# A change to a kernel

A Trainium2 kernel in raw Bass. Each change is traced through the code before it is run; then its result is given, and at the end why.

## The inputs

From the reference program:

~~~python
kernel_name = 'mk_conv_attn_hybrid_d2_conv_nchw512_r4_4c7895'
~~~

The reference program's inputs, by name, type and shape:

~~~text
x: float32 [4, 128, 16, 16]
L0_conv_wq: float32 [16, 128]
L0_conv_bq: float32 [16]
L0_conv_wk: float32 [16, 128]
L0_conv_bk: float32 [16]
L0_conv_wv: float32 [128, 128]
L0_conv_bv: float32 [128]
L0_conv_gamma: float32 [1]
L1_attn_Wk: float32 [128, 128]
L1_attn_Wq: float32 [128, 128]
L1_attn_Wv: float32 [128, 128]
L1_ffn_gate_w: float32 [8, 128]
L1_ffn_w1: float32 [8, 512, 128]
L1_ffn_b1: float32 [8, 512]
L1_ffn_w2: float32 [8, 128, 512]
L1_ffn_b2: float32 [8, 128]
~~~

## The kernel

This version passes the check below. Parts that the changes do not touch are left out, as marked.

~~~python
import numpy as np
import concourse.bass as bass
from concourse import mybir
from concourse.alu_op_type import AluOpType as ALU
from contextlib import ExitStack
B, C, H, W = 4, 128, 16, 16
TOK = H * W
T = B * TOK
HALF = T // 2
NHALF = T // HALF
C8 = C // 8
QK = 2 * C8
HEADS, DK = 8, 16
E, HID = 8, 512
MT = HID // 128
K2N = 2
K8 = W // K2N
WQ, W4 = 4, 4
TILES = HALF // 128
# ... lines 20 to 25 stand in the diff
    ACT = mybir.ActivationFunctionType
    AX = mybir.AxisListType
    comb_rows_dram = nc.dram_tensor("comb_rows", (NHALF, E, HALF), f32, kind="Internal").ap()
    with ExitStack() as ctx:
        def sb(name, shape, dt=f32):
            return ctx.enter_context(nc.sbuf_tensor(name, shape, dt))
        def sem(name):
            return ctx.enter_context(nc.semaphore(name))
        cst = sb("cst", [128, CONSTS])
        ident, avg, cen = cst[:, ID0:ID0 + 128], cst[:, AVG0:AVG0 + 128], cst[:, CEN0:CEN0 + 128]
        ones_par = cst[:, ONE0:ONE0 + 64].rearrange("p (g c) -> p g c", g=2)
        row16 = cst[:, ROW0:ROW0 + 1]
        index = cst[:, INDEX0:INDEX0 + E]
        convw_sb = sb("convw_sb", [128, QK + C])
        convb_sb = sb("convb_sb", [96 + C8, 1])
        bv_sb = sb("bv_sb", [128, C])
        gamma_sb = sb("gamma_sb", [128, 1])
        attw_sb = sb("attw_sb", [128, 5 * 128])
# ... lines 44 to 50 stand in the diff
        x_sb = sb("x_sb", [128, T])
        t1 = sb("t1", [128, T])
        t2 = x_sb
        xn = sb("xn", [128, T])
        dev = sb("dev", [128, T])
        sq = sb("sq", [128, T])
        table = sb("table", [1, 1])
        room = sb("room", [128, 8192])
        combB = room[:, 0:4096].rearrange("p (e t) -> p e t", e=E)
        G = room[:, 4096:4096 + GR * HALF].rearrange("p (g t) -> p g t", g=GR)
        part = room[:, 6144:7168].rearrange("p (s t) -> p s t", s=2)
        A = room[:, 0:2048].rearrange("p (k w v) -> p w k v", k=K8, w=W)
        S = room[:, 2048:4096].rearrange("p (q w k v) -> p q w k v", q=WQ, w=W4, k=K8)
# ... lines 64 to 66 left out
        nv, ny = (sb(n, [128, 2, TILES]) for n in ("nv", "ny"))
        half_power, euler = (sb(n, [128, TILES]) for n in ("half_power", "euler"))
        cmax = sb("cmax", [128, WQ, W4 * K8])
        csum = sb("csum", [128, WQ, W4, K8])
        crcp = sb("crcp", [128, WQ, W4, K8])
        g_top = sb("g_top", [128, TILES, 8])
        g_at = sb("g_at", [128, TILES, 8], mybir.dt.uint32)
        g_oh1 = sb("g_oh1", [128, TILES, E])
        g_oh2 = sb("g_oh2", [128, TILES, E])
        g_gap, g_exp, g_sum, g_rcp = (sb(n, [128, TILES]) for n in ("g_gap", "g_exp", "g_sum", "g_rcp"))
        comb = sb("comb", [128, NHALF, TILES, E])
        combT = room[0:E, 7168:8192]
# ... lines 79 to 97 stand in the diff
        convb_in, bv_in, czero, tzero = sem("convb_in"), sem("bv_in"), sem("czero"), sem("tzero")
        convw_in, attw_in, cst_in = sem("convw_in"), sem("attw_in"), sem("cst_in")
        w1_in, w2_in = [sem(f"w1_in{e}") for e in range(E)], [sem(f"w2_in{s}") for s in range(2)]
        w1h_ready, w1l_ready = sem("w1h_ready"), sem("w1l_ready")
        proj_done, cq_ready, ck_ready = sem("proj_done"), sem("cq_ready"), sem("ck_ready")
        vT_done, vT_ready, energy_done = sem("vT_done"), sem("vT_ready"), sem("energy_done")
        cmax_ready, shifted, exp_ready = sem("cmax_ready"), sem("shifted"), sem("exp_ready")
        csum_ready, crcp_ready, A_ready = sem("csum_ready"), sem("crcp_ready"), sem("A_ready")
        conv_done, t1_ready = sem("conv_done"), sem("t1_ready")
        table_loaded = sem("table_loaded")
        centered, dev_ready, sq_ready = sem("centered"), sem("dev_ready"), sem("sq_ready")
        var_done, spread_done, rstd_ready, xn_ready = sem("var_done"), sem("spread_done"), sem("rstd_ready"), sem("xn_ready")
        qkv_done, act_kq_ready, dve_kq_ready = sem("qkv_done"), sem("act_kq_ready"), sem("dve_kq_ready")
        v_done, v_ready, vzero = sem("v_done"), sem("v_ready"), sem("vzero")
        raw_done, max_ready = sem("raw_done"), sem("max_ready")
        nmT_done, nmT_ready = sem("nmT_done"), sem("nmT_ready")
        score_done, prob_ready, paired, pv_done = sem("score_done"), sem("prob_ready"), sem("paired"), sem("pv_done")
        sums_done = sem("sums_done")
        rcp_ready, att_ready, t2_ready = sem("rcp_ready"), sem("att_ready"), sem("t2_ready")
        logits_done, x2h_ready, x2l_ready = sem("logits_done"), sem("x2h_ready"), sem("x2l_ready")
        gstep, gap_ready, gexp_ready, comb_ready = sem("gstep"), sem("gap_ready"), sem("gexp_ready"), sem("comb_ready")
        onehot_ready, gsum_ready, grcp_ready = sem("onehot_ready"), sem("gsum_ready"), sem("grcp_ready")
# ... lines 120 to 126 stand in the diff
        def cols(p):
            return slice(p * HALF, (p + 1) * HALF)
        RAW_BANKS = [(4, 5), (6, 7)]
        SCORE_BANKS = [[(0, 1), (2, 3)], [(0, 1), (4, 5)], [(2, 3), (0, 1)], [(4, 5), (2, 3)]] + 4 * [[(4, 5), (6, 7)]]
        PV_BANK = [6, 0, 4, 4]
        SUM_BANK = [7, 1, 5, 5]
# ... lines 133 to 141 stand in the diff
        FIRST_KQ, SECOND_KQ = (6, 7, 4, 1), ((3, 0), (2, 0), (1, 0), (3, TOK))
        KQ_BANK = (4, 5, 6, 7)
        V_BANK = [1, 4]
        WARM_BANK = [3, 4, 0, 1]
# ... lines 146 to 162 stand in the diff
        def paired_by(u, s):
            return 2 * sum(PAIRED[:u]) + s + 1
        def raw_slot(n):
            r = n - RAW0
# ... lines 167 to 173 stand in the diff
        def _(sp):
            for p in range(NHALF):
                sp.dma_start(x_sb[:, cols(p)], x_in[:, cols(p)]).then_inc(x_in_s[p], 16)
            sp.dma_start(cst[:, :], consts).then_inc(cst_in, 16)
            sp.dma_start(attw_sb[:, :], attw).then_inc(attw_in, 16)
            for e in range(2):
                sp.dma_start(w1raw[e][:, :], w1[:, e * HID:(e + 1) * HID]).then_inc(w1_in[e], 16)
            sp.dma_start(gate_sb[:, :], gate).then_inc(cst_in, 16)
            sp.dma_start(b2_sb[:, :], b2).then_inc(cst_in, 16)
            sp.dma_start(b1_sb[:, :], b1).then_inc(cst_in, 16)
# ... lines 184 to 193 left out
            for e in range(2, E):
                sp.dma_start(w1raw[e][:, :], w1[:, e * HID:(e + 1) * HID]).then_inc(w1_in[e], 16)
            for n in range(2):
                half = slice(n * E // 2, (n + 1) * E // 2)
                sp.dma_start(w2_sb[:, half, :], w2[:, half, :]).then_inc(w2_in[n], 16)
            for p in range(NHALF):
                comb_everywhere(p, 0)
                comb_everywhere(p, 1)
            for p in range(NHALF):
                sp.wait_ge(acc_done, E * (p + 1))
                sp.dma_start(out[:, cols(p)], t2[:, cols(p)]).then_inc(out_sent, 16)
            sp.wait_ge(out_sent, 16 * NHALF)
        @block.gpsimd
        def _(pool):
# ... lines 208 to 215 stand in the diff
                nc.gpsimd.tensor_tensor(a, a, crcp[:, q].unsqueeze(3).broadcast_to([128, W4, K8, W]), ALU.mult)\
                    .then_inc(A_ready, 1)
            def low_weights(e):
                pool.wait_ge(w1h_ready, e + 1)
# ... lines 220 to 226 stand in the diff
                j = slice(2 * s, 2 * s + 2)
# ... lines 228 to 235 stand in the diff
                    pool.wait_ge(acc_done, k)
                nc.gpsimd.tensor_tensor(t2[:, cols(p)], t2[:, cols(p)], part[:, s, :], ALU.add).then_inc(acc_done, 1)
            def rstd(n):
                pool.wait_ge(nv_ready, n + 1)
                if n >= 2:
                    pool.wait_ge(spread_done, n - 1)
                k = len(norm_tiles(n))
                nc.gpsimd.tensor_tensor(ny[:, n % 2, 0:k], nv[:, n % 2, 0:k], half_power[:, 0:k], ALU.pow)\
                    .then_inc(rstd_ready, 1)
            def gate_exp(p):
# ... lines 246 to 258 left out
            rstd(4)
            for n in range(STEPS):
                for p in range(NHALF):
                    if n == GATING[p] + G_EXP:
                        gate_exp(p)
                if n == NORM + 2:
                    rstd(5)
                if n in SCORES:
                    for s in range(2):
# ... lines 268 to 276 stand in the diff
            act.dma_start(convw_sb[:, :], convw).then_inc(convw_in, 16)
            act.dma_start(convb_sb[:, :], convb).then_inc(convb_in, 16)
            act.dma_start(bv_sb[:, :], bv.partition_broadcast(128)).then_inc(bv_in, 16)
            act.dma_start(gamma_sb[:, :], gamma.partition_broadcast(128)).then_inc(bv_in, 16)
            act.wait_ge(tzero, 1)
            nc.scalar.activation(table[0:1, 0:1], table[0:1, 0:1], ACT.Exp).then_inc(table_loaded, 1)
            act.wait_ge(convb_in, 16)
            act.wait_ge(czero, 1)
            for p in range(NHALF):
# ... lines 286 to 289 left out
                nc.scalar.activation(ck[32:32 + C8, pair, :], PS[32:32 + C8, p, 0:TOK].rearrange("c (b n) -> c b n", b=2),
# ... lines 291 to 296 left out
            def norm_square(n):
                c = NORM_COLS[n]
                act.wait_ge(centered, n + 1)
                nc.scalar.activation(sq[:, c], PS[:, CEN_BANK[n], 0:c.stop - c.start], ACT.Square).then_inc(sq_ready, 1)
            def norm_dev(n):
                c = NORM_COLS[n]
                nc.scalar.activation(dev[:, c], PS[:, CEN_BANK[n], 0:c.stop - c.start], ACT.Copy).then_inc(dev_ready, 1)
            def high_weights(e):
                act.wait_ge(w1_in[e], 16)
# ... lines 306 to 317 stand in the diff
                    nc.scalar.activation(kT[g][:, c], src, ACT.Copy).then_inc(act_kq_ready, 1)
                else:
                    nc.scalar.activation(qT[g][:, c], src, ACT.Identity, bias=row16).then_inc(act_kq_ready, 1)
            def first_heads(n):
                act.wait_ge(qkv_done, n + 1)
                heads_out(n, PS[:, FIRST_KQ[n], 0:TOK], NORM_COLS[0])
            def second_heads(n):
                act.wait_ge(qkv_done, 4 + n + 1)
                bank, c = SECOND_KQ[n]
                heads_out(n, PS[:, bank, c:c + TOK], NORM_COLS[1])
            def other_heads(n):
                act.wait_ge(qkv_done, 8 + n + 1)
# ... lines 330 to 337 stand in the diff
                    nc.scalar.activation(dst[:, :, 48 * par:48 * par + DK], src[:, :, DK * par:DK * (par + 1)], ACT.Copy)\
                        .then_inc(v_ready, 1)
            def exps(u, s):
# ... lines 341 to 356 stand in the diff
            conv_exp(1)
            high_weights(0)
            high_weights(1)
            for q in range(2, WQ):
                conv_exp(q)
            for e in range(2, E):
                high_weights(e)
            for n in range(2):
                norm_square(n)
# ... lines 366 to 382 left out
            other_heads(0)
            load_table(ACT.Gelu)
            other_heads(1)
            for n in range(STEPS):
                if n in SCORES:
                    for s in range(2):
                        exps(SCORES[n], s)
                gelu(n)
                for h in HEADS_AT.get(n, ()):
# ... lines 392 to 398 stand in the diff
                if n == NORM:
                    norm_square(5)
                    norm_dev(5)
        @block.vector
        def _(dve):
            nc.vector.memset(table[0:1, 0:1], 0.0).then_inc(tzero, 1)
            dve.wait_ge(convb_in, 16)
            dve.wait_ge(czero, 1)
            for p in range(NHALF):
# ... lines 408 to 411 left out
                nc.vector.tensor_scalar(ck[0:C8, pair, :], PS[0:C8, p, 0:TOK].rearrange("c (b n) -> c b n", b=2),
# ... lines 413 to 418 left out
            def shift(q):
# ... lines 420 to 423 left out
                nc.vector.tensor_tensor(S[:, q].rearrange("p w k v -> p (w k) v"), e,
                                        cmax[:, q].unsqueeze(2).broadcast_to([128, W4 * K8, W]),
                                        ALU.subtract).then_inc(shifted, 1)
# ... lines 427 to 444 left out
            def conv_add(n):
                c, b = NORM_COLS[n], NORM_COLS[n].start // TOK
                k = (c.stop - c.start) // TOK
# ... lines 448 to 450 left out
                nc.vector.scalar_tensor_tensor(
                    t1[:, c].rearrange("p (b n) -> p b n", b=k), PS[:, 4 + b:4 + b + k, 0:TOK],
# ... lines 453 to 470 left out
                nc.vector.tensor_tensor(xn[:, c], dev[:, c], PS[:, VAR_BANK[n], 0:c.stop - c.start],
                                        ALU.mult).then_inc(xn_ready, 1)
            def heads_out(n):
                g = n // 2
                dve.wait_ge(qkv_done, n + 1)
                src, c = PS[:, FIRST_KQ[n], 0:TOK], NORM_COLS[0]
                if n % 2 == 0:
                    nc.vector.tensor_copy(kT[g][:, c], src).then_inc(dve_kq_ready, 1)
                else:
# ... lines 480 to 492 stand in the diff
                for g in range(2):
                    dve.wait_ge(nmT_done, 2 * b + g + 1)
                    nc.vector.tensor_tensor(kT[g][:, tok], kT[g][:, tok], PS[:, NMT_BANK[b][g], 0:TOK], ALU.add)\
                        .then_inc(nmT_ready, 1)
            def max_rows():
                for g in range(2):
                    dve.wait_ge(nmT_done, 4 + g + 1)
                    nc.vector.tensor_tensor(kT[g][:, cols(1)], kT[g][:, cols(1)], PS[:, 4 + g, :], ALU.add)\
                        .then_inc(nmT_ready, 1)
            def attend(b):
                tok = slice(b * TOK, (b + 1) * TOK)
                dve.wait_ge(sums_done, 2 * (b + 1))
                nc.vector.reciprocal(att[:, b % 2, :], PS[:, SUM_BANK[b], 0:TOK]).then_inc(rcp_ready, 1)
                dve.wait_ge(rcp_ready, b + 1)
                dve.wait_ge(pv_done, 2 * (b + 1))
                nc.vector.tensor_tensor(att[:, b % 2, :], PS[:, PV_BANK[b], 0:TOK], att[:, b % 2, :], ALU.mult)\
# ... lines 509 to 515 left out
            def low_x2(n):
                c = NORM_COLS[n]
                dve.wait_ge(x2h_ready, n - 2)
                nc.vector.tensor_tensor(x2l[:, c], xn[:, c], x2h[:, c].bitcast(f32), ALU.subtract)\
                    .then_inc(x2l_ready, 1)
            def spread(v):
                return v.unsqueeze(2).broadcast_to([128, TILES, E])
            def top_logits(p):
                dve.wait_ge(logits_done, p + 1)
                for t in range(TILES):
                    last = nc.vector.max(g_top[:, t, :], PS[:, GATE_BANK[p], t * E:(t + 1) * E])
                then(last)
            def top_experts(p):
                for t in range(TILES):
                    last = nc.vector.max_index(g_at[:, t, :], g_top[:, t, :], PS[:, GATE_BANK[p], t * E:(t + 1) * E])
                then(last)
                nc.vector.tensor_tensor(g_gap[:, :], g_top[:, :, 1], g_top[:, :, 0], ALU.subtract)\
                    .then_inc(gap_ready, 1)
                for k, onehot in enumerate((g_oh1, g_oh2)):
                    nc.vector.tensor_tensor(onehot[:, :, :], index.unsqueeze(1).broadcast_to([128, TILES, E]),
                                            spread(g_at[:, :, k]), ALU.is_equal).then_inc(onehot_ready, 1)
            def top_weights(p):
                dve.wait_ge(gexp_ready, p + 1)
                dve.wait_ge(onehot_ready, 2 * (p + 1))
                nc.vector.tensor_scalar(g_sum[:, :], g_exp[:, :], 1.0, None, ALU.add).then_inc(gsum_ready, 1)
                then(nc.vector.tensor_tensor(g_oh2[:, :, :], g_oh2[:, :, :], spread(g_exp[:, :]), ALU.mult))
                dve.wait_ge(gsum_ready, p + 1)
                nc.vector.reciprocal(g_rcp[:, :], g_sum[:, :]).then_inc(grcp_ready, 1)
                then(nc.vector.tensor_tensor(g_oh1[:, :, :], g_oh1[:, :, :], g_oh2[:, :, :], ALU.add))
                dve.wait_ge(grcp_ready, p + 1)
                nc.vector.tensor_tensor(comb[:, p], g_oh1[:, :, :], spread(g_rcp[:, :]), ALU.mult)\
                    .then_inc(comb_ready, 1)
# ... lines 548 to 557 stand in the diff
                if k >= 2:
                    dve.wait_ge(acc_done, k - 1)
                nc.vector.scalar_tensor_tensor(part[:, k % 2, :], PS[:, Y_BANK[k % 2], :], b2_sb[:, k % E:k % E + 1],
                                               combB[:, k % E, :], ALU.add, ALU.mult).then_inc(part_ready, 1)
            for n in range(3):
                conv_add(n)
            norm_variance(0)
            norm_variance(1)
            norm_out(0)
            norm_out(1)
            for n in range(2, 4):
                heads_out(n)
            dve.wait_ge(vzero, 2)
# ... lines 571 to 591 left out
            for n in range(STEPS):
                if raw_slot(n):
                    raw_max(*raw_slot(n))
                if n == RAW0 + RAW_STEPS:
                    max_rows()
                if n in ATTENDS:
                    attend(ATTENDS[n])
                if n == NORM + 2:
                    norm_variance(5)
                if n == NORM + 3:
                    norm_out(5)
                    high_x2(5)
                    low_x2(5)
# ... lines 605 to 611 stand in the diff
                    if g == G_LOGITS:
                        top_logits(p)
                    if g == G_ORDER:
                        top_experts(p)
                    if g == G_WEIGHTS:
                        top_weights(p)
                    if g == G_ROWS:
                        comb_rows(p)
            weigh(VISITS - 1)
            dve.wait_ge(part_ready, VISITS)
            dve.wait_ge(acc_done, VISITS - 1)
            nc.vector.tensor_tensor(t2[:, cols(1)], t2[:, cols(1)], part[:, (VISITS - 1) % 2, :], ALU.add).then_inc(acc_done, 1)
        @block.tensor
        def _(pe):
            mm = nc.tensor.matmul
            pe.wait_ge(convw_in, 16)
            for p in range(NHALF):
                pe.wait_ge(x_in_s[p], 16)
                x2 = x_sb[:, cols(p)].rearrange("c (b g n) -> c g b n", b=2, g=K2N)
                for g in range(K2N):
                    mm(PS[64 + 32 * g:64 + 32 * g + C8, p, :].rearrange("c (b w h) -> c b w h", b=2, w=W),
                       convw_sb[:, 0:C8], x_sb[:, cols(p)].rearrange("c (b h w) -> c b w h", b=2, h=H),
                       start=True, stop=True)
                for g in range(K2N):
                    last = mm(PS[32 * g:32 * g + C8, p, 0:TOK].rearrange("c (b n) -> c b n", b=2), convw_sb[:, C8:QK],
                              x2[:, g], start=True, stop=True)
                last.then_inc(proj_done, 1)
            def energy(q):
                if q == 0:
                    pe.wait_ge(cq_ready, 2 * NHALF)
                    pe.wait_ge(ck_ready, 2 * NHALF)
                for w in range(W4):
                    for b in range(B):
                        last = mm(PS[32 * b:32 * (b + 1), q, w * K8 * W:(w + 1) * K8 * W],
                                  cq[:, b, W4 * q + w, :, :].rearrange("c h k -> c (h k)"), ck[:, b, :],
                                  start=True, stop=True)
                last.then_inc(energy_done, 1)
            x_k = x_sb[:, :].rearrange("c (n k) -> c k n", k=K8)
            def conv_values(i):
                for k in range(4 * i, 4 * i + 4):
                    last = mm(PS[:, 4 + i, (k % 4) * C:(k % 4 + 1) * C], x_k[:, k, :], convw_sb[:, QK:QK + C],
                              start=True, stop=True)
                last.then_inc(vT_done, 1)
            def conv_apply(g):
# ... lines 656 to 658 left out
                for k in range(K8):
                    for b in range(B):
                        rows = slice(32 * b, 32 * (b + 1))
                        last = mm(PS[:, 4 + b, g * 128:(g + 1) * 128], vT[rows, k, :],
                                  A[rows, 8 * g:8 * (g + 1), k, :], start=(k == 0), stop=(k == K8 - 1))
                        if g and k == K8 - 1:
                            last.then_inc(conv_done, 1)
            def norm_center(n):
# ... lines 667 to 671 left out
                mm(PS[:, CEN_BANK[n], 0:c.stop - c.start], cen, (t1 if n < 3 else t2)[:, c], start=True, stop=True)\
                    .then_inc(centered, 1)
            def norm_var(n):
                pe.wait_ge(sq_ready, n + 1)
                for j, t in enumerate(norm_tiles(n)):
                    last = mm(PS[:, VAR_BANK[n], j:j + 1], sq[:, t * 128:(t + 1) * 128], avg[:, 0:1],
                              start=True, stop=True)
                last.then_inc(var_done, 1)
            def norm_spread(n):
                pe.wait_ge(rstd_ready, n + 1)
                for j in range(len(norm_tiles(n))):
                    last = nc.tensor.transpose(PS[:, VAR_BANK[n], j * 128:(j + 1) * 128],
                                               ny[:, n % 2, j:j + 1].broadcast_to([128, 128]), ident)
                last.then_inc(spread_done, 1)
            def project_first(n):
# ... lines 687 to 692 left out
                mm(PS[:, FIRST_KQ[n], 0:TOK], attw_sb[:, w * 128:(w + 1) * 128], xn[:, 0:TOK], start=True, stop=True)\
                    .then_inc(qkv_done, 1)
            def project_second(n):
# ... lines 696 to 703 left out
                mm(PS[:, bank, c:c + TOK], attw_sb[:, w * 128:(w + 1) * 128], xn[:, TOK:HALF], start=True, stop=True)\
                    .then_inc(qkv_done, 1)
            def project_other(n):
                w = 2 * (n % 2) + n // 2
                mm(PS[:, KQ_BANK[n], :], attw_sb[:, w * 128:(w + 1) * 128], xn[:, cols(1)], start=True, stop=True)\
                    .then_inc(qkv_done, 1)
            def project_half(n, i):
                w, c = 2 * (n % 2) + n // 2, HALF + i * TOK
                last = mm(PS[:, KQ_BANK[n], i * TOK:(i + 1) * TOK], attw_sb[:, w * 128:(w + 1) * 128],
                          xn[:, c:c + TOK], start=True, stop=True)
                if i:
                    last.then_inc(qkv_done, 1)
            def warm(stage, count, n=HID):
                pe.wait_ge(w1h_ready, 1)
                for _ in range(count):
                    mm(PS[:, WARM_BANK[stage], 0:n], w1h[0][:, 0:128], w1h[0][:, 0:n], start=True, stop=True)
            def project_v(p):
                pe.wait_ge(act_kq_ready, 7 if p else 5)
                for t in range(TILES):
                    last = mm(PS[:, V_BANK[p], t * 128:(t + 1) * 128],
                              xn[:, p * HALF + t * 128:p * HALF + (t + 1) * 128],
                              attw_sb[:, 512:640], start=True, stop=True)
                last.then_inc(v_done, 1)
            def head_rows(j):
                return slice(32 * j, 32 * j + 32)
            def raw_scores(t, s):
# ... lines 730 to 737 left out
                for g in range(2):
                    for a, bank in enumerate(RAW_BANKS[s]):
                        rows = head_rows(2 * s + a)
                        last = mm(PS[:, bank, g * TOK:(g + 1) * TOK], kT[g][rows, t * 128:(t + 1) * 128],
                                  qT[g][rows, b * TOK:(b + 1) * TOK], start=True, stop=True)
                last.then_inc(raw_done, 1)
            def raw_heads(t, g):
                if t == TILES and g == 0:
                    pe.wait_ge(act_kq_ready, 10)
                    pe.wait_ge(v_ready, 2 * NHALF)
                else:
                    pe.wait_ge(max_ready, 2 * t + g)
                b = t // 2
                for j in range(4):
                    last = mm(PS[:, 4 + j, 0:TOK], kT[g][head_rows(j), t * 128:(t + 1) * 128],
                              qT[g][head_rows(j), b * TOK:(b + 1) * TOK], start=True, stop=True)
                last.then_inc(raw_done, 1)
            def image_max_transpose(b):
                pe.wait_ge(max_ready, 4 * (b + 1))
                if b:
                    pe.wait_ge(prob_ready, 2)
# ... lines 759 to 771 stand in the diff
                if u == 0:
                    pe.wait_ge(v_ready, 2)
                    pe.wait_ge(xn_ready, 3)
                pe.wait_ge(nmT_ready, 2 * (b + 1))
                if u == 1 and s == 0:
                    pe.wait_ge(prob_ready, 1)
                if u == 1 and s == 1:
                    pe.wait_ge(max_ready, 4 * 2 - 1)
                if u == 2 and s == 0:
                    pe.wait_ge(prob_ready, 3)
                if u == 3 and s == 0:
                    pe.wait_ge(prob_ready, 5)
                tok = slice(b * TOK, (b + 1) * TOK)
                for mt in range(2):
                    m = slice(b * TOK + mt * 128, b * TOK + (mt + 1) * 128)
                    for a, bank in enumerate(SCORE_BANKS[u][s]):
                        rows = head_rows(2 * s + a)
                        last = mm(PS[:, bank, mt * TOK:(mt + 1) * TOK], qT[g][rows, m], kT[g][rows, tok],
                                  start=True, stop=True)
                last.then_inc(score_done, 1)
            def scores_of_four(u):
                b, g = u // 2, u % 2
                pe.wait_ge(nmT_ready, 6)
                pe.wait_ge(prob_ready, 2 * u)
                if u == 6:
                    pe.wait_ge(t2_ready, 3)
                tok = slice(b * TOK, (b + 1) * TOK)
                for mt in range(2):
                    m = slice(b * TOK + mt * 128, b * TOK + (mt + 1) * 128)
                    for j in range(4):
                        last = mm(PS[:, 4 + j, mt * TOK:(mt + 1) * TOK], qT[g][head_rows(j), m],
                                  kT[g][head_rows(j), tok], start=True, stop=True)
                        if mt and j % 2:
                            last.then_inc(score_done, 1)
            def values(u):
                b, g = u // 2, u % 2
                pe.wait_ge(prob_ready, 2 * u + 2)
                if u == 0:
                    pe.wait_ge(max_ready, 4 * 2)
                if g == 0 and b >= 2:
# ... lines 812 to 819 stand in the diff
                b, g = u // 2, u % 2
                pe.wait_ge(prob_ready, 2 * u + 2)
                if PAIRED[u]:
# ... lines 823 to 831 stand in the diff
            def logits(p):
                pe.wait_ge(xn_ready, 5 + p)
                for t in range(TILES):
                    last = mm(PS[:, GATE_BANK[p], t * E:(t + 1) * E], xn[:, p * HALF + t * 128:p * HALF + (t + 1) * 128],
                              gate_sb[:, :], start=True, stop=True)
                last.then_inc(logits_done, 1)
            def comb_rows(p):
                pe.wait_ge(comb_ready, p + 1)
                for t in range(TILES):
                    last = nc.tensor.transpose(PS[0:E, GATE_BANK[p], t * 128:(t + 1) * 128], comb[:, p, t, :], ident)
                last.then_inc(combT_done, 1)
            def up(n):
                e, p, m = n // MT % E, n // (MT * E), n % MT
                if m == 0 and p == 0:
                    pe.wait_ge(w1l_ready, e + 1)
                if n >= 2:
                    pe.wait_ge(gelu_done, n - 1)
                if n % (MT * E) == 0:
                    pe.wait_ge(x2h_ready, p + 2)
                o, ms = PS[:, U_BANK[n % 2], :], slice(m * 128, (m + 1) * 128)
                mm(o, w1h[e][:, ms], x2h[:, cols(p)], start=True, stop=False)
                mm(o, w1l[e][:, ms], x2h[:, cols(p)], start=False, stop=False)
                if n % (MT * E) == 0:
                    pe.wait_ge(x2l_ready, p + 2)
                mm(o, w1h[e][:, ms], x2l[:, cols(p)], start=False, stop=True).then_inc(up_done, 1)
            def down(n):
                k, m = n // MT, n % MT
                e = k % E
                if m == 0:
                    if k in (0, E // 2):
                        pe.wait_ge(w2_in[k // (E // 2)], 16)
                    if k >= 2:
                        pe.wait_ge(part_ready, k - 1)
                    if k == 1:
                        pe.wait_ge(combT_ready, 1)
                y, ms = PS[:, Y_BANK[k % 2], :], slice(m * 128, (m + 1) * 128)
                if n < SPLIT0:
                    pe.wait_ge(gelu_done, n + 1)
# ... lines 870 to 880 stand in the diff
            for i in range(2):
                conv_values(i)
            for g in range(2):
                conv_apply(g)
            pe.wait_ge(cst_in, 64)
            warm(0, 2)
            norm_center(0)
            norm_center(1)
            norm_var(0)
# ... lines 890 to 942 left out
            for n in range(STEPS):
# ... lines 944 to 947 left out
                if n in SCORES:
                    scores_of_four(SCORES[n])
# ... lines 950 to 954 left out
                for p in range(NHALF):
# ... lines 956 to 964 left out
                if n in ATTENDS:
                    for u in (2 * ATTENDS[n], 2 * ATTENDS[n] + 1):
# ... lines 967 to 972 left out
            for n in range(STEPS - LAGS[-1], STEPS):
                down(n)
def kernel(**inputs):
# ... lines 976 to 978 left out
    def by_parity(w):
        w = w.reshape(C, HEADS // 2, 2, DK).transpose(0, 2, 1, 3)
        return np.pad(w, ((0, 0), (0, 0), (0, 0), (0, 32 - DK))).reshape(C, 256)
# ... lines 982 to 984 left out
    consts[:, ONE0:ONE0 + DK] = 1.0
    consts[:, ONE0 + 32 + DK:ONE0 + 64] = 1.0
    consts[:, CEN0:CEN0 + 128] = np.eye(128) - 1.0 / C
    consts[:, ROW0] = np.arange(128) % 32 == DK
    consts[:, INDEX0:INDEX0 + E] = np.arange(E)
    arrays = {
        "x": a["x"].reshape(B, C, TOK).transpose(1, 0, 2).reshape(C, T),
        "convw": np.concatenate([a["L0_conv_wq"].T, a["L0_conv_wk"].T, a["L0_conv_wv"].T], axis=1),
# ... lines 993 to 997 left out
        "gate": a["L1_ffn_gate_w"].T,
        "w1": a["L1_ffn_w1"].transpose(2, 0, 1).reshape(C, E * HID),
        "w2": a["L1_ffn_w2"].reshape(E, C, MT, 128).transpose(3, 0, 2, 1).reshape(128, E, HID),
        "b1": a["L1_ffn_b1"].reshape(E, MT, 128).transpose(2, 0, 1).reshape(128, E * MT),
        "b2": a["L1_ffn_b2"].T,
# ... lines 1003 to 1006 left out
    args = [nc.dram_tensor(k, v.shape, mybir.dt.from_np(v.dtype), kind="ExternalInput").ap()
            for k, v in arrays.items()]
    out = nc.dram_tensor("out", (C, T), mybir.dt.float32, kind="ExternalOutput").ap()
# ... lines 1010 to 1012 left out
~~~

## The check

Each version is built for the chip and then run in the instruction-level simulator with its race detector on. The run must end, and the outputs must be finite and agree with the reference within bounds. A version can fail by a data race, a semaphore race, a deadlock, NaN or inf, wrong values, a read of memory that it has not written, or a refusal by the build. The simulator fills memory that was never written with NaN and refuses most reads of bytes that still belong to an earlier tile.

## Change 1, to the kernel above

~~~diff
--- before.py
+++ after.py
@@ -20,6 +20,7 @@
 EPS = 1e-5
 GR, HR = 4, 4
 BIG = 1e38
+W2_ORDER = [3, 4, 5, 6, 7, 0, 1, 2]
 ID0, AVG0, CEN0, ONE0, ROW0, INDEX0, CONSTS = 0, 128, 256, 384, 448, 449, 457
 def hybrid_program(nc, x_in, convw, convb, bv, gamma, attw, gate, w1, w2, b1, b2, consts, out):
     f32, f32r = mybir.dt.float32, mybir.dt.float32r
@@ -44,7 +45,9 @@
         gate_sb = sb("gate_sb", [128, E])
         b2_sb = sb("b2_sb", [128, E])
         b1_sb = sb("b1_sb", [128, E * MT])
-        w1raw = [sb(f"w1raw{e}", [128, HID]) for e in range(E)]
+        with ExitStack() as early:
+            w1raw = [early.enter_context(nc.sbuf_tensor(f"w1raw{e}", [128, HID], f32)) for e in range(E)]
+        w2h = [sb(f"w2h{e}", [128, HID], f32r) for e in range(E)]
         w1h = [sb(f"w1h{e}", [128, HID], f32r) for e in range(E)]
         w1l = [sb(f"w1l{e}", [128, HID], f32r) for e in range(E)]
         w2_sb = sb("w2_sb", [128, E, HID])
@@ -79,19 +82,22 @@
         x2h = sb("x2h", [128, T], f32r)
         x2l = sb("x2l", [128, T], f32r)
         att = sb("att", [128, 2, TOK])
+        kT = [sb(f"kT{g}", [128, T]) for g in range(2)]
+        qT = [sb(f"qT{g}", [128, T]) for g in range(2)]
+        other_nmx = sb("other_nmx", [128, 2, TILES, 128])
+        other_vpad = sb("other_vpad", [128, TILES, HEADS, 32])
+        shared_probs = sb("shared_probs", [128, 2, 4, 2, TOK])
         with ExitStack() as early:
-            def attention(name, shape):
-                return early.enter_context(nc.sbuf_tensor(name, shape, f32))
-            kT = [attention(f"kT{g}", [128, T]) for g in range(2)]
-            qT = [attention(f"qT{g}", [128, T]) for g in range(2)]
-            nmx = attention("nmx", [128, 2, T // 128, 128])
-            pairs = attention("pairs", [128, 2, 4, TOK])
-            probs = attention("probs", [128, 4, 4, 2, TOK])
-            vpad = attention("vpad", [128, T // 128, HEADS, 32])
-        w2l = [sb(f"w2l{e}", [128, HID], f32r) for e in range(E)]
-        w2h = [sb(f"w2h{e}", [128, HID], f32r) for e in range(E)]
+            pairs = early.enter_context(nc.sbuf_tensor("pairs", [128, 2, 4, TOK], f32))
+        w2l = {e: sb(f"w2l{e}", [128, HID], f32r) for e in W2_ORDER[4:]}
+        with ExitStack() as early:
+            first_probs = early.enter_context(nc.sbuf_tensor("first_probs", [128, 2, 4, 2, TOK], f32))
+            first_nmx = early.enter_context(nc.sbuf_tensor("first_nmx", [128, 2, TILES, 128], f32))
+            first_vpad = early.enter_context(nc.sbuf_tensor("first_vpad", [128, TILES, HEADS, 32], f32))
         Gh = sb("Gh", [128, GR, HALF], f32r)
         Gl = sb("Gl", [128, GR, HALF], f32r)
+        w2l.update({e: sb(f"w2l{e}", [128, HID], f32r) for e in W2_ORDER[:4]})
+        nmx, vpad = (first_nmx, other_nmx), (first_vpad, other_vpad)
         PS = ctx.enter_context(nc.psum_tensor("PS", [128, 8, 512], f32))
         x_in_s = [sem(f"x_in{p}") for p in range(NHALF)]
         nv_ready, powers = sem("nv_ready"), sem("powers")
@@ -120,7 +126,8 @@
         combT_done, combT_ready, comb_out = sem("combT_done"), sem("combT_ready"), sem("comb_out")
         combB_in = [sem(f"combB_in{e}") for e in range(E)]
         w2h_ready, w2l_ready = sem("w2h_ready"), sem("w2l_ready")
-        g_high, g_low = sem("g_high"), sem("g_low")
+        g_high = {name: sem(f"g_high_{name}") for name in ("act", "dve")}
+        g_low = {name: sem(f"g_low_{name}") for name in ("dve", "pool")}
         up_done, gelu_done, down_done = sem("up_done"), sem("gelu_done"), sem("down_done")
         part_ready, acc_done, out_sent = sem("part_ready"), sem("acc_done"), sem("out_sent")
         block = ctx.enter_context(nc.Block())
@@ -133,9 +140,9 @@
         PAIRED = [True, True, False, False, True, True, True, True]
         NMT_BANK = [(3, 2), (2, 3)]
         VISITS = NHALF * E
-        LAGS = [1] * 9 + [2] + [3] * (MT * VISITS - 10)
+        LAGS = [1] * 9 + [2, 3, 4, 2, 3, 4] + [5, 2, 3, 4] * 2 + [5, 2] + [3] * (MT * VISITS - 25)
         STEPS = MT * VISITS
-        WEIGH_LAG = 8
+        WEIGH_LAG = 9
         NORM_COLS = 2 * [slice(0, TOK), slice(TOK, HALF), slice(HALF, T)]
         CEN_BANK = [0, 1, 2, 2, 3, 4]
         VAR_BANK = [3, 5, 0, 6, 7, 5]
@@ -146,17 +153,25 @@
         U_BANK, Y_BANK, GATE_BANK = (0, 1), (2, 3), (3, 4)
         GATING = [0, 32]
         RAW0, RAW_STEPS, NORM = 2, 8, 27
-        SCORES, ATTENDS = {11: 4, 14: 5, 19: 6, 22: 7}, {16: 2, 24: 3}
+        SCORES, ATTENDS = {11: 4, 15: 5, 19: 6, 23: 7}, {16: 2, 24: 3}
         HEADS_AT = {0: (2, 3)}
         VALUES_AT = 1
         G_LOGITS, G_ORDER, G_EXP, G_WEIGHTS, G_ROWS = 0, 1, 2, 2, 4
-        SPLIT0 = MT * E
-        HIGH_W2 = {26: 0, 27: 1, 29: 2, 30: 3, 31: 4, 33: 5, 34: 6, 35: 7}
-        LOW_W2 = {27: 0, 28: 1, 30: 2, 31: 3, 37: 4, 39: 5, 41: 6, 43: 7}
+        SPLIT0, SECOND = 3 * MT, MT * E
+        HIGH_W2 = {n: e for n, e in enumerate(W2_ORDER)}
+        LOW_W2 = {**{n + 1: e for n, e in enumerate(W2_ORDER[:4])}, 26: 7, 27: 0, 29: 1, 31: 2}
+        def high_engine(n):
+            return "dve" if n < SECOND else "act"
+        def low_engine(n):
+            return "pool" if n < SECOND and n % 2 else "dve"
+        def high_count(n):
+            return sum(high_engine(k) == high_engine(n) for k in range(SPLIT0, n + 1))
+        def low_count(n):
+            return sum(low_engine(k) == low_engine(n) for k in range(SPLIT0, n + 1))
         def downs(n):
-            lag = [LAGS[k] - (k - 1 in SCORES) for k in (n - 1, n) if k >= 0]
-            done = [max(0, k + 1 - l) for k, l in zip((n - 1, n)[-len(lag):], lag)]
-            return range(done[0] if n else 0, done[-1])
+            return range(max(0, n - LAGS[n - 1]) if n else 0, n + 1 - LAGS[n])
+        def probs_of(u):
+            return (first_probs if u < 2 else shared_probs)[:, u % 2]
         def norm_tiles(n):
             cols = NORM_COLS[n]
             return range(cols.start // 128, cols.stop // 128)
@@ -167,7 +182,7 @@
             return (TILES + r // 2, r % 2) if 0 <= r < RAW_STEPS else None
         def weigh_visit(n):
             for k in range(VISITS):
-                if n == MT * k + WEIGH_LAG + (k == E) - (k > E):
+                if n == MT * k + WEIGH_LAG - 2 * (k > E):
                     return k
             return None
         @block.sync
@@ -208,8 +223,9 @@
             nc.gpsimd.memset(room[0:32 + C8, 5120:7680], 0.0).then_inc(czero, 1)
             nc.gpsimd.memset(half_power[:, :], -0.5)
             nc.gpsimd.memset(euler[:, :], float(np.exp(1.0))).then_inc(powers, 1)
-            nc.gpsimd.memset(vpad[:, :, :, :], 0.0).then_inc(vzero, 1)
-            nc.gpsimd.memset(nmx[:, :, :, :], 0.0).then_inc(vzero, 1)
+            for p in range(NHALF):
+                nc.gpsimd.memset(vpad[p][:, :, :, :], 0.0).then_inc(vzero, 1)
+                nc.gpsimd.memset(nmx[p][:, :, :, :], 0.0).then_inc(vzero, 1)
             for q in range(WQ):
                 pool.wait_ge(crcp_ready, q + 1)
                 a = A[:, q * W4:(q + 1) * W4, :, :]
@@ -220,7 +236,12 @@
                 nc.gpsimd.tensor_tensor(w1l[e][:, :], w1raw[e][:, :], w1h[e][:, :].bitcast(f32), ALU.subtract)\
                     .then_inc(w1l_ready, 1)
             def low_weights2(e):
-                pool.wait_ge(w2h_ready, e + 1)
+                pool.wait_ge(w2h_ready, W2_ORDER.index(e) + 1)
+                if e == W2_ORDER[0]:
+                    pool.wait_ge(pv_done, 4)
+                    pool.wait_ge(sums_done, 4)
+                if e == W2_ORDER[4]:
+                    pool.wait_ge(sums_done, 8)
                 nc.gpsimd.tensor_tensor(w2l[e][:, :], w2_sb[:, e, :], w2h[e][:, :].bitcast(f32), ALU.subtract)\
                     .then_inc(w2l_ready, 1)
             def pair(u, s):
@@ -228,8 +249,12 @@
                 pool.wait_ge(prob_ready, 2 * u + s + 1)
                 if u >= 2:
                     pool.wait_ge(sums_done, u - 1)
-                nc.gpsimd.tensor_tensor(pairs[:, u % 2, j, :], probs[:, u % 4, j, 0, :], probs[:, u % 4, j, 1, :],
+                nc.gpsimd.tensor_tensor(pairs[:, u % 2, j, :], probs_of(u)[:, j, 0, :], probs_of(u)[:, j, 1, :],
                                         ALU.add).then_inc(paired, 1)
+            def low_gelu(n):
+                pool.wait_ge(g_high["dve"], high_count(n))
+                nc.gpsimd.tensor_tensor(Gl[:, n % GR, :], G[:, n % GR, :], Gh[:, n % GR, :].bitcast(f32), ALU.subtract)\
+                    .then_inc(g_low["pool"], 1)
             def accumulate(k, s, p):
                 pool.wait_ge(part_ready, k + 1)
                 if not (isinstance(k, int) and k == 0):
@@ -268,9 +293,11 @@
                         pair(SCORES[n], s)
                 if n in LOW_W2:
                     low_weights2(LOW_W2[n])
-                if n >= WEIGH_LAG and n % MT == 0:
-                    k = (n - WEIGH_LAG) // MT
-                    accumulate(k, k % 2, k // E)
+                for k in range(VISITS - 2):
+                    if n == MT * k + WEIGH_LAG - (k >= E):
+                        accumulate(k, k % 2, k // E)
+                if n >= SPLIT0 and low_engine(n) == "pool":
+                    low_gelu(n)
             accumulate(VISITS - 2, 0, 1)
         @block.scalar
         def _(act):
@@ -306,12 +333,13 @@
                 nc.scalar.activation(w1h[e][:, :], w1raw[e][:, :], ACT.Copy).then_inc(w1h_ready, 1)
             def high_weights2(e):
                 act.wait_ge(w2_in[e // (E // 2)], 16)
-                if e == 0:
-                    act.wait_ge(pv_done, 8)
+                act.wait_ge(w1l_ready, e + 1)
                 nc.scalar.activation(w2h[e][:, :], w2_sb[:, e, :], ACT.Copy).then_inc(w2h_ready, 1)
             def high_gelu(n):
                 act.wait_ge(gelu_done, n + 1)
-                nc.scalar.activation(Gh[:, n % GR, :], G[:, n % GR, :], ACT.Copy).then_inc(g_high, 1)
+                act.wait_ge(down_done, n - GR + 1)
+                nc.scalar.activation(Gh[:, n % GR, :], G[:, n % GR, :], ACT.Copy)\
+                    .then_inc(g_high["act"], 1)
             def heads_out(n, src, c):
                 g = n // 2
                 if n % 2 == 0:
@@ -330,8 +358,8 @@
                 heads_out(n, PS[:, KQ_BANK[n], :], cols(1))
             def values_out(p):
                 act.wait_ge(v_done, p + 1)
-                act.wait_ge(vzero, 2)
-                dst = vpad[:, TILES * p:TILES * (p + 1), :, :].rearrange("p t h c -> p (t h c)")\
+                act.wait_ge(vzero, 2 * (p + 1))
+                dst = vpad[p][:, :, :, :].rearrange("p t h c -> p (t h c)")\
                     .rearrange("p (th r) -> p th r", r=64)
                 src = PS[:, V_BANK[p], :].rearrange("p (th r) -> p th r", r=32)
                 for par in range(2):
@@ -341,16 +369,19 @@
                 banks = SCORE_BANKS[u][s]
                 act.wait_ge(score_done, 2 * u + s + 1)
                 if u >= 4:
-                    act.wait_ge(pv_done, u - 3)
-                    act.wait_ge(sums_done, u - 3)
-                nc.scalar.activation(probs[:, u % 4, 2 * s:2 * s + 2, :, :].rearrange("p a b c -> p (a b c)"),
+                    act.wait_ge(pv_done, u - 1)
+                    act.wait_ge(sums_done, u - 1)
+                nc.scalar.activation(probs_of(u)[:, 2 * s:2 * s + 2, :, :].rearrange("p a b c -> p (a b c)"),
                                      PS[:, banks[0]:banks[-1] + 1, :].rearrange("p a b -> p (a b)"), ACT.Exp,
                                      scale=DK ** -0.5).then_inc(prob_ready, 1)
             def gelu(n):
                 c = MT * (n // MT % E) + n % MT
                 act.wait_ge(up_done, n + 1)
-                if n >= GR:
-                    act.wait_ge(down_done, n - GR + 1)
+                k = n - GR
+                if 0 <= k < SPLIT0:
+                    act.wait_ge(down_done, k + 1)
+                if k >= SPLIT0:
+                    act.wait_ge(g_low[low_engine(k)], low_count(k))
                 nc.scalar.activation(G[:, n % GR, :], PS[:, U_BANK[n % 2], :], ACT.Gelu, bias=b1_sb[:, c:c + 1])\
                     .then_inc(gelu_done, 1)
             conv_exp(0)
@@ -392,7 +423,7 @@
                     other_heads(h)
                 if n == VALUES_AT:
                     values_out(1)
-                if n >= SPLIT0:
+                if n >= SECOND:
                     high_gelu(n)
                 if n in HIGH_W2:
                     high_weights2(HIGH_W2[n])
@@ -480,13 +511,15 @@
                     nc.vector.tensor_scalar(qT[g][:, c], src, row16, None, ALU.add).then_inc(dve_kq_ready, 1)
             def raw_max(t, s):
                 dve.wait_ge(raw_done, 2 * t + s + 1)
+                if t == TILES:
+                    dve.wait_ge(vzero, 4)
                 if t < TILES:
                     banks = RAW_BANKS[s]
                     src = PS[:, banks[0]:banks[1] + 1, :].rearrange("p b (g m) -> p b g m", g=2)
-                    dst = nmx[:, :, t, :].rearrange("p g (j c) -> p j g c", c=32)[:, 2 * s:2 * s + 2, :, DK]
+                    dst = nmx[0][:, :, t, :].rearrange("p g (j c) -> p j g c", c=32)[:, 2 * s:2 * s + 2, :, DK]
                 else:
                     src = PS[:, 4:8, 0:TOK]
-                    dst = nmx[:, s, t, :].rearrange("p (j c) -> p j c", c=32)[:, :, DK]
+                    dst = nmx[1][:, s, t - TILES, :].rearrange("p (j c) -> p j c", c=32)[:, :, DK]
                 nc.vector.tensor_reduce(dst, src, AX.X, ALU.max, negate=True).then_inc(max_ready, 1)
             def image_max_rows(b):
                 tok = slice(b * TOK, (b + 1) * TOK)
@@ -548,10 +581,18 @@
             def comb_rows(p):
                 dve.wait_ge(combT_done, p + 1)
                 nc.vector.tensor_copy(combT[:, cols(p)], PS[0:E, GATE_BANK[p], :]).then_inc(combT_ready, 1)
+            def high_gelu(n):
+                dve.wait_ge(gelu_done, n + 1)
+                if n == SPLIT0:
+                    dve.wait_ge(pv_done, 4)
+                    dve.wait_ge(sums_done, 4)
+                if n >= SPLIT0 + GR:
+                    dve.wait_ge(down_done, n - GR + 1)
+                nc.vector.tensor_copy(Gh[:, n % GR, :], G[:, n % GR, :]).then_inc(g_high["dve"], 1)
             def low_gelu(n):
-                dve.wait_ge(g_high, n - SPLIT0 + 1)
+                dve.wait_ge(g_high[high_engine(n)], high_count(n))
                 nc.vector.tensor_tensor(Gl[:, n % GR, :], G[:, n % GR, :], Gh[:, n % GR, :].bitcast(f32), ALU.subtract)\
-                    .then_inc(g_low, 1)
+                    .then_inc(g_low["dve"], 1)
             def weigh(k):
                 dve.wait_ge(down_done, MT * (k + 1))
                 dve.wait_ge(combB_in[k % E], 16 * (k // E + 1))
@@ -605,7 +646,9 @@
                 k = weigh_visit(n)
                 if k is not None:
                     weigh(k)
-                if n >= SPLIT0:
+                if SPLIT0 <= n < SECOND:
+                    high_gelu(n)
+                if n >= SPLIT0 and low_engine(n) == "dve":
                     low_gelu(n)
                 for p in range(NHALF):
                     g = n - GATING[p]
@@ -759,13 +802,13 @@
                 for g in range(2):
                     for t in range(2):
                         last = nc.tensor.transpose(PS[:, NMT_BANK[b][g], t * 128:(t + 1) * 128],
-                                                   nmx[:, g, 2 * b + t, :], ident)
+                                                   nmx[0][:, g, 2 * b + t, :], ident)
                     last.then_inc(nmT_done, 1)
             def max_transpose():
                 pe.wait_ge(max_ready, 4 * TILES)
                 for g in range(2):
                     for t in range(TILES):
-                        last = nc.tensor.transpose(PS[:, 4 + g, t * 128:(t + 1) * 128], nmx[:, g, TILES + t, :], ident)
+                        last = nc.tensor.transpose(PS[:, 4 + g, t * 128:(t + 1) * 128], nmx[1][:, g, t, :], ident)
                     last.then_inc(nmT_done, 1)
             def scores(u, s):
                 b, g = u // 2, u % 2
@@ -812,8 +855,8 @@
                     pe.wait_ge(t2_ready, b)
                 for mt in range(2):
                     for j in range(4):
-                        last = mm(PS[head_rows(j), PV_BANK[b], 0:TOK], vpad[:, 2 * b + mt, 2 * j + g, :],
-                                  probs[:, u % 4, j, mt, :], start=(g == 0 and mt == 0), stop=(g == 1 and mt == 1),
+                        last = mm(PS[head_rows(j), PV_BANK[b], 0:TOK], vpad[b // 2][:, 2 * (b % 2) + mt, 2 * j + g, :],
+                                  probs_of(u)[:, j, mt, :], start=(g == 0 and mt == 0), stop=(g == 1 and mt == 1),
                                   skip_group_check=True)
                 last.then_inc(pv_done, 1)
             def sums(u):
@@ -823,9 +866,10 @@
                     pe.wait_ge(paired, paired_by(u, 1))
                 if g == 0 and b >= 2:
                     pe.wait_ge(t2_ready, b)
+                    pe.wait_ge(prob_ready, 4 * b + 4)
                 for mt in range(1 if PAIRED[u] else 2):
                     for j in range(4):
-                        addend = pairs[:, u % 2, j, :] if PAIRED[u] else probs[:, u % 4, j, mt, :]
+                        addend = pairs[:, u % 2, j, :] if PAIRED[u] else probs_of(u)[:, j, mt, :]
                         last = mm(PS[head_rows(j), SUM_BANK[b], 0:TOK], ones_par[:, g, :], addend,
                                   start=(g == 0 and mt == 0), stop=(g == 1), skip_group_check=True)
                 last.then_inc(sums_done, 1)
@@ -870,11 +914,11 @@
                     mm(y, w2_sb[:, e, ms], G[:, n % GR, :], start=(m == 0), stop=(m == MT - 1)).then_inc(down_done, 1)
                     return
                 if m == 0:
-                    pe.wait_ge(w2l_ready, e + 1)
-                pe.wait_ge(g_high, n - SPLIT0 + 1)
+                    pe.wait_ge(w2l_ready, W2_ORDER.index(e) + 1)
+                pe.wait_ge(g_high[high_engine(n)], high_count(n))
                 mm(y, w2h[e][:, ms], Gh[:, n % GR, :], start=(m == 0), stop=False)
                 mm(y, w2l[e][:, ms], Gh[:, n % GR, :], start=False, stop=False)
-                pe.wait_ge(g_low, n - SPLIT0 + 1)
+                pe.wait_ge(g_low[low_engine(n)], low_count(n))
                 mm(y, w2h[e][:, ms], Gl[:, n % GR, :], start=False, stop=(m == MT - 1)).then_inc(down_done, 1)
             for q in range(WQ):
                 energy(q)
~~~

### Trace

1. Hunks in order.
 - `W2_ORDER` is new, and `w2h` takes the bytes of `w1raw`.
 - The attention buffers are split. `pairs` is overlaid by `w2l` of 7,0,1,2. `first_probs`, `first_nmx` and `first_vpad` are overlaid by `Gh`, `Gl` and `w2l` of 3,4,5,6.
 - `g_high` and `g_low` become semaphores per engine.
 - `LAGS`, `WEIGH_LAG`, `SCORES`, `SPLIT0`, `HIGH_W2`, `LOW_W2`, `downs` and `weigh_visit` change.
 - Pool: four memsets, new waits in `low_weights2`, odd `low_gelu`, new accumulate steps.
 - Scalar: waits in `high_weights2`, `high_gelu`, `values_out`, `exps`, `gelu`.
 - Vector: `raw_max` wait, `high_gelu` for 12..31.
 - PE: indices into the split buffers, a `prob_ready` wait in `sums`, new counts in `down`.

2. Space per partition. Old attention block: kT and qT 16384, nmx 8192, pairs 8192, probs 32768, vpad 8192, in all 73728. New: 16384 + 4096 + 4096 + 16384 + 8192 + 24576 = 73728. The last block is 16384 + 4096 + 4096, and `Gh` 8192 + `Gl` 8192 + four `w2l` 8192 fill it exactly. `w2h` adds nothing over `w1raw`. The total does not grow.

3. Can `w2h[e]` overwrite a live `w1raw[e]`? Readers are scalar `high_weights(e)` and pool `low_weights(e)`. `act.wait_ge(w1l_ready, e + 1)` covers the pool read, which itself waited on `w1h_ready`; the scalar engine waited on `w1_in[e]` for the DMA. At step 0, e=3 needs 4; at step 4, e=7 needs 8. The printed pool step loop holds no `low_weights`, so these calls precede it and nothing circles back.

4. `Gh` covers first_probs slot 0, `Gl` slot 1. Readers are values for u=0,1, and the pool's pairs. `high_gelu(12)` waits `pv_done` 4 and `sums_done` 4, and sums waited for `paired`. Pool `low_gelu(13)` waits g_high dve 2, behind those waits. `w2l[3]`, `w2l[4]` cover `first_nmx`; `w2l[5]`, `w2l[6]` cover `first_vpad`, last read by values(3). Pool waits `pv_done` 4 at e=3. The nmx transposes come before the scores through `nmT_ready`. `w2l[7]` onward covers `pairs`, closed by `sums_done` 8.

5. Shared probs: u=4 writes the slot of u=2 and waits `pv_done` 3, `sums_done` 3. u=7 waits 6, which values(5) gives at PE step 16. The count u-1 names u-2 exactly.

6. Memset counts: vpad0, nmx0, vpad1, nmx1 raise `vzero` to 1..4. `values_out(0)` needs 2, `values_out(1)` needs 4, the vector program waits 2 before its loop, and `raw_max` at t=4 waits 4. Each Q7 core runs its instructions in order, so an earlier memset completes no later than the next.

7. `downs`: LAGS has 9+6+8+2+39 = 64 entries. n=8 gives 7; n=9,10,11 are empty; n=12 gives 8..10; 13..15 empty; 16 gives 11..14; 20 gives 15..18; 24 gives 19..22; 25 empty; 26 gives 23; 63 gives 60; the tail gives 61..63. Each index occurs once.

8. Slot waits. gelu(15) has k=11 and needs down(11), at PE step 16. Does PE step 16 need gelu(15)? up(16) needs `gelu_done` 15, which is gelu(14). sums(4) needs `prob_ready` 12, from exps(5) at scalar step 15, before gelu(15). Vector `high_gelu(15)` waits there too, while down(14) needs only vector work of step 14. down(13) needs pool `low_gelu(13)`, behind accumulate(1), which needs weigh(1) at vector step 13. No cycle.

9. Middle: `high_gelu(19)` needs `down_done` 16, down(15) at PE step 20. down(16) there needs `part_ready` 3, weigh(2) at vector step 17, and `w2l_ready` 2. down(18) needs step 18 work, whose `high_gelu(18)` needs `down_done` 15 from step 16. PE step 24 repeats this: down(20) needs weigh(3) at 21, and `high_gelu(23)` waits for down(19). down(28) at step 31 needs `w2l_ready` 5, from pool step 26, after `sums_done` 8 at PE step 24.

10. Counts: `high_count(12)`=1, (31)=20, (32)=1 on act. `low_count`: 12→1 and 32→11 on dve, 13→1 and 31→10 on pool. Each semaphore has one incrementing engine. G reuse: gelu(16) waits low(12), which waited high(12), so both readers are finished. Gh and Gl reuse: high(n) waits `down_done` n-3, and low(n) follows high(n). At 32 the scalar high copy waits 29, down(28) at PE step 31.

11. Weigh steps: k=0 at 9, k=1 at 13, k=8 at 41, k=9 at 43, k=14 at 63, k=15 after the loop. weigh(9) needs `down_done` 40, down(39) at step 42. down(40) at step 43 needs `part_ready` 9, weigh(8) at 41. Accumulate has k=8 at pool step 40, which only waits; no pool low copy follows step 31. It runs to k=13 at step 60, then 14 after the loop.

12. PSUM: exps(5) reads banks 4 to 7, and values(4) and sums(4) write banks 4 and 5. With scores(5) at step 15, up(16) no longer covers exps(5). `pe.wait_ge(prob_ready, 4 * b + 4)` stands in `sums` only, while `values(4)` waits `prob_ready` 10. If values were issued first, bank 4 would race. The order of the two calls in lines 967 to 972 is left out. The vector `attend` awaits `sums_done` before `pv_done`, which is in keeping with sums issued first. The same holds for scores(7) and step 24. The printed lines show no failure here.

13. Operands: vector `tensor_copy` SBUF to SBUF into f32r and pool subtract in SBUF are legal; the pool touches no PSUM. `w2_sb` is still read directly for n<12, experts 0..2. `W2_ORDER.index(e) + 1` matches the issue order 3,4,5,6,7,0,1,2 of both `HIGH_W2` and `LOW_W2`. The split into three products keeps the values close to fp32.

14. Weighing: overlays, counts and step order all close. The riskiest new access is the PV and sums write into banks 4 and 5 beside exps(5), closed by the new `prob_ready` wait if sums is issued first. A bank race is the remaining risk. The forecast is a pass.

Verdict before the run: it passes the check (chance of passing: 86 in 100).

### Result

The version passed the check. It also gave the right result on a Trainium2 chip.

## Why change 1 passed

A near version failed with a data race:

~~~text
PsumBankConflict: PSUM bank conflict (core 0): PE WRITE(PS) and the earlier Activation READ(PS) both use PSUM bank 5, partitions 0-31, and nothing orders them: the earlier instruction is Activation instruction #80 and engine PE is only synchronized with Activation instructions through #79.
Prior Instruction I-450 : ACT Activation wait:S[sums_done]>=4 out=[dt.float32@shared_probs_set+2048:[[4096, 128], [1, 1024]]] in=[dt.float32@PS_set+2048:[[4096, 128], [1, 1024]], 0, 0.25, 0] func=ActivationFunctionType.Exp  update:S[prob_ready]++1
[cut]
~~~

From that version to this one:

~~~diff
--- before.py
+++ after.py
@@ -867,4 +867,5 @@
                 if g == 0 and b >= 2:
                     pe.wait_ge(t2_ready, b)
+                    pe.wait_ge(prob_ready, 4 * b + 4)
                 for mt in range(1 if PAIRED[u] else 2):
                     for j in range(4):
~~~

The easiest place to break is the reuse of banks 4 and 5. `SCORE_BANKS` gives `exps(5, 0)` banks 4 and 5. The tables `PV_BANK` and `SUM_BANK` put `values(4)` in bank 4 and `sums(4)` in bank 5. `SCORES` moves scores 5 to step 15, so its exponentials precede `gelu(15)`. At step 16 `up(16)` waits for `gelu_done` only up to 15, which is `gelu(14)`. `values(4)` waits for `prob_ready` 10, and the pair wait of `sums(4)` covers only u=4.

The added `pe.wait_ge(prob_ready, 4 * b + 4)` demands 12 for b=2 and 16 for b=3, so both halves of exps 5 or 7 have finished.

The near version lacks that line. Its I-450 waits for `sums_done` 4, writes `shared_probs` from element 2048 and reads PSUM from element 2048, that is banks 4 and 5: `exps(5, 0)`, Activation instruction #80. PE was synchronized only through #79. In the scalar program `gelu(14)` comes directly before `exps(5, 0)`, so #79 is `gelu(14)`, the one `up(16)` waits for. The writer is not printed; bank 5 makes it likely `sums(4)`. That the first conflict is in bank 5 suggests sums is issued before values, so one wait protects both banks.

The rule that two engines on one bank and quadrant need an order stands in the message and in the Trainium skill's PSUM page.

The trace in hindsight. The forecast was right. Step 12 decided it: it saw that `up(16)` no longer covers exps(5) and named the new `prob_ready` wait. It rested on the left-out lines that order the `values` and `sums` calls, inferring sums first from `attend`. The pass and the bank named in the near version's message support that order. The pass also agrees with the overlays of steps 3 to 5 and with the absence of a deadlock in steps 8 and 9.

To carry over. When a schedule table moves a PSUM reader later, recount which wait still orders the next writer of those banks on the other engine. A wait that covered it through an unrelated instruction may now stop one instruction short.
